# A change to a kernel

A Trainium2 kernel in raw Bass. Each change is traced through the code before it is run; then its result is given, and at the end why.

## The inputs

The reference program's inputs, by name, type and shape:

~~~text
L0_attn_a_x: float32 [2, 1024, 128]
L0_attn_a_Wq: float32 [128, 128]
L0_attn_a_Wk: float32 [128, 128]
L0_attn_a_Wv: float32 [128, 128]
L0_attn_a_Wo: float32 [128, 128]
L0_attn_b_fwd_a_logit: float32 [128]
L0_attn_b_fwd_Wx: float32 [128, 128]
L0_attn_b_fwd_bx: float32 [128]
L0_attn_b_fwd_Wgx: float32 [128, 128]
L0_attn_b_fwd_bgx: float32 [128]
L0_attn_b_fwd_Wga: float32 [128, 128]
L0_attn_b_fwd_bga: float32 [128]
L0_attn_b_fwd_Wo: float32 [128, 128]
L0_attn_b_fwd_bo: float32 [128]
L0_attn_b_bwd_a_logit: float32 [128]
L0_attn_b_bwd_Wx: float32 [128, 128]
L0_attn_b_bwd_bx: float32 [128]
L0_attn_b_bwd_Wgx: float32 [128, 128]
L0_attn_b_bwd_bgx: float32 [128]
L0_attn_b_bwd_Wga: float32 [128, 128]
L0_attn_b_bwd_bga: float32 [128]
L0_attn_b_bwd_Wo: float32 [128, 128]
L0_attn_b_bwd_bo: float32 [128]
L0_attn_b_ld_W: float32 [128, 128]
L0_attn_b_ld_b: float32 [128]
L0_ffn_weight: float32 [128, 128]
L0_ffn_alpha: float32 [1]
L0_ffn_bias: float32 [128]
L1_attn_a_Wq: float32 [128, 128]
L1_attn_a_Wk: float32 [128, 128]
L1_attn_a_Wv: float32 [128, 128]
L1_attn_a_Wo: float32 [128, 128]
L1_attn_a_bo: float32 [128]
L1_attn_b_W_query: float32 [16, 128, 8]
L1_attn_b_W_key: float32 [16, 128, 8]
L1_attn_b_W_val: float32 [16, 128, 8]
L1_attn_b_W_out: float32 [16, 8, 128]
L1_ffn_Wg: float32 [128, 8]
L1_ffn_We: float32 [128, 128]
L1_ffn_be: float32 [128]
~~~

## The kernel

This version passes the check below. Parts that the changes do not touch are left out, as marked.

~~~python
from contextlib import ExitStack
import numpy as np
import concourse.bass as bass
from concourse import mybir
ALU = mybir.AluOpType
ACT = mybir.ActivationFunctionType
AX = mybir.AxisListType
F32 = mybir.dt.float32
BF16 = mybir.dt.bfloat16
F16 = mybir.dt.float16
P = 128
B, S = 2, 1024
N = B * S
NC = N // 512
NT = N // P
H, D = 16, 8
NP = 9
R = NP * D
M0 = P - 3
SCALE = float(D) ** -0.5
LN_EPS = 1e-5
DEN_EPS = 1e-8
HALF = 16
QT = P - 1 - 2 * HALF
WT = -(-S // QT)
QW = WT * QT
KW = WT * P
PADW = HALF + QW + HALF + 3
# ... lines 29 to 31 left out
UNITS = B * H
KT = S // P
VC = 3 * D + 1
LO_F = 11 * P // 2
RING_W, RING_F = 4, 4
LEAD = 5
BODY_W = B * RING_W
W_NAMES = ["wq0", "wk0", "wv0", "wo0", "f_x", "f_gx", "f_ga", "f_o", "b_x", "b_gx", "b_ga", "b_o", "ld",
# ... lines 40 to 46 stand in the diff
    with ExitStack() as ctx:
        def sb(name, shape, dt=F32):
            return ctx.enter_context(nc.sbuf_tensor(name, shape, dt))
        def sem(name):
            return ctx.enter_context(nc.semaphore(name))
        q_dram = nc.dram_tensor("q_dram", (P, 3, B * QW), BF16).ap()
        k_dram = nc.dram_tensor("k_dram", (3, P, B * KW), BF16).ap()
        bank = [ctx.enter_context(nc.psum_tensor(f"bank{i}", [P, 512], F32)) for i in range(2)]
        wide = ctx.enter_context(nc.psum_tensor("wide", [P, 6, 512], F32))
        def bk(i):
            return wide[:, i, :] if i < 6 else bank[i - 6][:, :]
        x = sb("x", [P, N])
        xcsq = sb("xcsq", [P, 2 * N])
        xc, sq = xcsq[:, 0:N], xcsq[:, N:2 * N]
        xp = sb("xp", [P, B, PADW])
        W = sb("W", [P, len(W_NAMES), P])
        bias = sb("bias", [P, len(B_NAMES)])
        wgs = sb("wgs", [P, E])
        ident = sb("ident", [P, P])
        identb = sb("identb", [P, P], BF16)
# ... lines 67 to 73 stand in the diff
        maskq = sb("maskq", [P, WT, P], BF16)
        maskk = sb("maskk", [P, WT, QT], BF16)
# ... lines 76 to 82 stand in the diff
        eas = sb("eas", [P, 4])
        big = sb("big", [P, 7 * N])
        xwin = big[:, 0:B * KW].rearrange("p (b t k) -> p b t k", b=B, t=WT)
        kf = big[:, B * KW:2 * B * KW]
        V = sb("V", [P, B * WT, H, D + 1])
# ... lines 88 to 90 left out
        pt = big[:, o:o + 4 * 1056].rearrange("p (n c) -> p n c", n=4)
        aT = sq
        pth = big[:, o:o + 4 * 1056].bitcast(BF16).rearrange("p (n c two) -> p n c two", n=4, two=2)[:, :, :, 1]
# ... lines 94 to 99 stand in the diff
        Kw, Qw = (a[:, :].rearrange("p (n c) -> p n c", n=RING_W) for a in (Ks, Qs))
        Kf, Qf = (a[:, 0:RING_F * S].rearrange("p (n c) -> p n c", n=RING_F) for a in (Ks, Qs))
        mx = sb("mx", [P, 2, KT, 2])
# ... lines 103 to 106 left out
        num = sb("num", [P, 2, WT, D])
# ... lines 108 to 110 left out
        q0m = sb("q0m", [P, B, H])
        s0 = big[0:H, o:o + B * WT * P].rearrange("p (b t k) -> p b t k", b=B, t=WT)
        s0s = sb("s0s", [H, B, 4])
        s0t = sb("s0t", [P, B, WT, H])
        o0 = sb("o0", [H, B, H, D + 1])
        o0s = sb("o0s", [H, B, D + 1])
        z0 = sb("z0", [H, B, H, D])
        q0x = sb("q0x", [H, B, 3])
# ... lines 119 to 123 left out
        me = sb("me", [P, NT, E])
        mw = sb("mw", [P, NT, E])
        moh = sb("moh", [P, NT * E])
        mloc = sb("mloc", [P, NT, E])
        mt1 = sb("mt1", [P, E, NT])
        mt2 = sb("mt2", [P, E, NT])
# ... lines 130 to 142 stand in the diff
        part_act = sem("part_act")
        part_dve = sem("part_dve")
        qk_out = [sem(f"qk_out{i}") for i in range(2)]
        v_mm, v_out = sem("v_mm"), sem("v_out")
        v_dve = sem("v_dve")
        lo_pool, lo_dve = sem("lo_pool"), sem("lo_dve")
        q0_copied, kf_done, q0_max = sem("q0_copied"), sem("kf_done"), sem("q0_max")
        aug_w = [sem(f"aug_w{i}") for i in range(RING_W)]
        aug_f = [sem(f"aug_f{i}") for i in range(RING_F)]
        mrow_w = [sem(f"mrow_w{i}") for i in range(RING_W)]
        mrow_f = [sem(f"mrow_f{i}") for i in range(RING_F)]
        st_ready = sem("st_ready")
        exp_done = sem("exp_done")
        sm_ready, sm_read = sem("sm_ready"), sem("sm_read")
        nm_ready = sem("nm_ready")
        mt_ready = sem("mt_ready")
        split_act = sem("split_act")
        split_dve = sem("split_dve")
        pv_steps = sem("pv_steps")
        evac = sem("evac")
        g0 = sem("g0")
        g0v = sem("g0v")
        g0a = sem("g0a")
        at_mm, at_out, o_mm = sem("at_mm"), sem("at_out"), sem("o_mm")
        f_mm = sem("f_mm")
        r_pe, r_act, r_dve, r_pool = sem("r_pe"), sem("r_act"), sem("r_dve"), sem("r_pool")
        m_pe, m_act, m_dve, m_y = sem("m_pe"), sem("m_act"), sem("m_dve"), sem("m_y")
        stored = sem("stored")
        def w(name):
            return W[:, WI[name], :]
        def bcol(name):
            return bias[:, BI[name]:BI[name] + 1]
        def xch(t, c):
            return t[:, 512 * c:512 * c + 512]
        def xn(c):
            b, o = c // 2, HALF + 512 * (c % 2)
            return xp[:, b, o:o + 512]
        def xnt(t):
            b, o = t // KT, HALF + P * (t % KT)
            return xp[:, b, o:o + P]
        QCH = [(b, t, min(5, WT - t)) for b in range(B) for t in range(0, WT, 5)]
        KCH = [(b, t, min(4, WT - t)) for b in range(B) for t in range(0, WT, 4)]
        def qk_chunks(layer):
            if layer == 0:
                for b, t, n in QCH:
                    yield 0, xp[:, b, HALF + t * QT:HALF + (t + n) * QT], n * QT, b * QW + t * QT
                for b, t, n in KCH:
                    yield 1, xwin[:, b, t:t + n, :], n * P, b * KW + t * P
            else:
                for i in range(2):
                    for c in range(NC):
                        yield i, xn(c), 512, 512 * c
# ... lines 195 to 197 left out
        V_BASE = [0, len(VCH[0]), len(VCH[0]) + NC, len(VCH[0]) + 2 * NC]
        AT_BASE = [0, len(QCH), len(QCH) + NC]
        ST_BASE = [0, UNITS, UNITS + UNITS * KT]
# ... lines 201 to 217 stand in the diff
            def store_parts(layer):
                for n, (i, _, cols, at) in enumerate(qk_chunks(layer), QK_BASE[layer]):
                    sp.wait_ge(part_dve, 2 * n + 2)
                    dst = (k_dram[:, :, at:at + cols].rearrange("a p c -> p a c") if i
                           else q_dram[:, :, at:at + cols])
                    sp.dma_start(dst, parts[:, n % 2, :, 0:cols]).then_inc(qk_out[n % 2], 16)
            def parts_stored(layer):
                n = QK_BASE[layer + 1]
                sp.wait_ge(qk_out[0], 16 * ((n + 1) // 2))
                sp.wait_ge(qk_out[1], 16 * (n // 2))
            def load_operands(q, k, h, qcols, kcols, loaded):
                w = q.shape[1]
                rows = q_dram[bass.ds(h * D, D), :, qcols:qcols + w].rearrange("d i t -> (d i) t")
                sp.dma_start(q[0:R, :], rows.unsqueeze(0).broadcast_to((3, 3 * D, w))).then_inc(loaded, 16)
                w = k.shape[1]
                for j in range(3):
                    rows = k_dram[j, bass.ds(h * D, D), kcols:kcols + w]
                    sp.dma_start(k[j * 24:j * 24 + 24, :],
                                 rows.unsqueeze(1).broadcast_to((D, 3, w))).then_inc(loaded, 16)
            def place_maximum(g, q, n, qt, slot, rows):
                sp.wait_ge(split_dve, 2 * g + 4)
                for i in range(3):
                    sp.dma_start(q[M0 + i:M0 + i + 1, slot, 0:n * qt], mp[0:n, slot, i, 0:qt]).then_inc(rows, 16)
            def windowed_attention():
# ... lines 242 to 249 left out
                def head(i, j, last):
                    h = i * RING_W + j
                    if not last:
                        sp.wait_ge(st_ready, B * h + B)
# ... lines 254 to 256 left out
                with sp.Fori(0, H // RING_W - 1) as i:
                    for j in range(RING_W):
                        head(i, j, False)
                for j in range(RING_W):
                    head(H // RING_W - 1, j, True)
            def full_attention(layer):
                def load(h, b, slot):
                    load_operands(Qf[:, slot, :], Kf[:, slot, :], h, b * S, b * S, aug_f[slot])
# ... lines 265 to 269 left out
                def slot(i, j, last):
# ... lines 271 to 273 left out
                    if not last:
                        sp.wait_ge(st_ready, ST_BASE[layer] + (s + 1) * KT)
                        load(i * (RING_F // B) + (RING_F + j) // B, j % B, j)
                with sp.Fori(0, UNITS // RING_F - 1) as i:
                    for j in range(RING_F):
# ... lines 279 to 291 stand in the diff
            for c in range(NC):
                sp.wait_ge(x_new, NC * (nst - 1) + c + 1)
                sp.dma_start(out[:, 512 * c:512 * c + 512], xch(x, c)).then_inc(stored, 16)
            sp.wait_ge(stored, 16 * NC)
        @block.gpsimd
        def _(pool):
# ... lines 298 to 318 stand in the diff
            select(maskq[:, :, 0:P - 1], ALU.is_gt, NEG, -HALF, [[QT, WT], [1, P - 1]], 0)
            select(maskq[:, :, 0:P - 1], ALU.is_gt, NEG, S + HALF, [[-QT, WT], [-1, P - 1]], 0)
            step(pool.memset(maskk[:, :, :], 0.0))
            select(maskk[:, :, :], ALU.is_ge, NEG, 0, [[0, WT], [-1, QT]], 1)
            select(maskk[:, :, :], ALU.is_ge, NEG, 2 * HALF, [[0, WT], [1, QT]], -1)
# ... lines 324 to 346 stand in the diff
            if nst > 0:
                with pool.Fori(0, UNITS // BODY_W) as i:
                    for j in range(BODY_W):
# ... lines 350 to 356 left out
                            remainder(j % 4, LO_F)
        @block.tensor
        def _(pe):
# ... lines 360 to 383 stand in the diff
            def project_qkv(layer):
                pe.wait_ge(xn_ready, NC * ({0: 0, 1: 4, 2: 6}[layer] + 1))
                if layer == 0:
                    pe.wait_ge(win_ready, 3)
                wn = ("wq%d" % layer, "wk%d" % layer)
                for n, (i, mov, cols, _) in enumerate(qk_chunks(layer), QK_BASE[layer]):
                    if n >= 2:
                        pe.wait_ge(part_dve, 2 * (n - 2) + 2)
                    mm(bk(n % 2)[:, 0:cols], w(wn[i]), mov).then_inc(qk_mm, 1)
                for g, (t0, k) in enumerate(VCH[layer], V_BASE[layer]):
                    if g >= 2:
                        pe.wait_ge(v_dve, 2 * g - 2)
                    for y in range(k):
                        t = t0 + y
                        lhs = xwin[:, t // WT, t % WT, :] if layer == 0 else xnt(t)
# ... lines 399 to 404 stand in the diff
                for b in range(B):
                    for t in range(0, WT, 5):
                        k = min(5, WT - t)
                        cols = kf[:, b * KW + t * P:b * KW + (t + k) * P].rearrange("p (t k) -> p t k", k=P)
                        ins = mm(bk(3 * b + t // 5)[0:H, 0:k * QT].rearrange("p (t k) -> p t k", k=QT),
                                 q0m[:, b, :], cols[:, :, HALF:HALF + QT])
                    ins.then_inc(g0, 1)
                pe.wait_ge(g0a, 2)
                for b in range(B):
                    for t in range(WT):
                        ins = nc.tensor.transpose(bk(6)[:, (b * WT + t) * H:(b * WT + t + 1) * H],
                                                  s0[:, b, t, :], ident[0:H, 0:H])
                ins.then_inc(g0, 1)
                pe.wait_ge(g0v, 4)
                for b in range(B):
                    for t in range(WT):
                        ins = mm(bk(7)[0:H, 160 * b:160 * b + H * (D + 1)], s0t[:, b, t, :],
                                 V[:, b * WT + t, :, :].rearrange("p h d -> p (h d)"),
# ... lines 423 to 425 left out
                for b in range(B):
                    ins = mm(bk(6)[:, 400 + b:401 + b], z0[:, b, :, :].rearrange("p h d -> p (h d)"),
                             ones[0:H, 0:1])
# ... lines 429 to 434 stand in the diff
                    k0, q0 = j % B * KW, j % B * QW
                    for t in range(0, WT, 4):
                        k = min(4, WT - t)
                        mm(bk(t // 4)[0:QT, 0:k * P], identb[0:QT, 0:QT],
                           maskq[0:QT, t:t + k, :].rearrange("p t k -> p (t k)"))
                        for y in range(t, t + k):
                            ins = mm(bk(t // 4)[0:QT, (y - t) * P:(y - t + 1) * P],
# ... lines 442 to 445 left out
                def turn(h, slot):
                    pe.wait_ge(sm_read, B * h + B + 1)
                    pe.wait_ge(split_dve, 2 * h + 1)
                    nc.tensor.transpose(bk(7)[0:B * WT, 0:QT], nm[0:QT, slot, :],
                                        ident[0:QT, 0:QT]).then_inc(mt_ready, 1)
                def scores(u, j):
                    pe.wait_ge(exp_done, u + 1)
                    k0, q0 = j % B * KW, j % B * QW
                    for t in range(0, WT, 5):
                        k = min(5, WT - t)
                        mm(bk(3 + t // 5)[:, 0:k * QT], identb[:, :],
# ... lines 457 to 501 left out
            def full_attention(layer):
# ... lines 503 to 511 left out
                def turn(u, j):
                    pe.wait_ge(nm_ready, u0 - UNITS + u + 1)
                    pe.wait_ge(split_dve, 2 * (G_BASE[layer] + u) + 1)
                    nc.tensor.transpose(bk(7)[0:KT, 0:P], nm[:, j, 0:KT], ident[:, :]).then_inc(mt_ready, 1)
# ... lines 516 to 566 left out
            def project_out(layer):
# ... lines 568 to 571 left out
                for n, (t, k, q) in enumerate(chunks):
                    if n >= 2:
                        pe.wait_ge(at_out, n0 + n - 1)
                    for y in range(k):
                        ins = nc.tensor.transpose(bk(n % 2)[:, y * q:(y + 1) * q], A[0:q, t + y, :], ident[0:q, 0:q])
                    ins.then_inc(at_mm, 1)
                pe.wait_ge(at_out, n0 + len(chunks))
# ... lines 579 to 585 stand in the diff
                    pe.wait_ge(xn_ready, NC * (1 + 2 * k) + c + 1)
                    mm(bk(4 + c), tern[:, :], xn(c)).then_inc(f_mm, 1)
            def recurrent():
                pe.wait_ge(xn_ready, NC * 3)
                n = 0
                for d in range(2):
                    p = "fb"[d]
                    for c in range(NC):
# ... lines 594 to 597 left out
                        mm(bk(c), w(p + "_x"), rg[:, 0, 512 * c:512 * c + 512]).then_inc(r_pe, 1)
                    for c in range(NC):
# ... lines 600 to 603 left out
                        mm(bk(4 + 2 * (n % 2)), w(p + "_gx"), u).then_inc(r_pe, 1)
                        mm(bk(5 + 2 * (n % 2)), w(p + "_ga"), u).then_inc(r_pe, 1)
                        n += 1
                pe.wait_ge(r_dve, R_SCAN)
                for c in range(NC):
                    mm(bk(c), w("f_o"), rg[:, 1, 512 * c:512 * c + 512], stop=False)
                    mm(bk(c), w("b_o"), rg[:, 2, 512 * c:512 * c + 512], start=False).then_inc(r_pe, 1)
                for c in range(NC):
                    pe.wait_ge(r_act, R_GELU2 + c + 1)
                    mm(bk(4 + c), w("ld"), rb[:, 0, 512 * c:512 * c + 512]).then_inc(r_pe, 1)
            def moe(k):
                pe.wait_ge(xn_ready, NC * (6 + 2 * k))
                for t in range(NT):
                    ins = mm(bk(0)[:, t * E:(t + 1) * E], xnt(t), wgs[:, :])
# ... lines 618 to 640 stand in the diff
                if stage in (1, 3):
                    ffn(stage // 2)
                if stage == 2:
# ... lines 644 to 649 left out
                    moe(stage // 2 - 2)
        @block.scalar
        def _(act):
# ... lines 653 to 663 stand in the diff
                    for b in range(B):
                        act.copy(xwin[:, b, :, P - 1:P],
                                 xp[:, b, HALF:HALF + 1].unsqueeze(1).broadcast_to((P, WT, 1))).then_inc(win_ready, 1)
                for n, (i, _, cols, at) in enumerate(qk_chunks(layer), QK_BASE[layer]):
# ... lines 668 to 671 left out
                    if layer == 0 and i == 1:
                        fn(kf[:, at:at + cols], bk(n % 2)[:, 0:cols], ACT.Copy).then_inc(kf_done, 1)
                    elif layer == 0 and at % QW == 0:
                        fn(q0f[:, at // QW:at // QW + 1], bk(n % 2)[:, 0:1], ACT.Copy).then_inc(q0_copied, 1)
                    fn(o[:, 0, :], bk(n % 2)[:, 0:cols], ACT.Copy).then_inc(part_act, 1)
                    act.wait_ge(part_dve, 2 * n + 1)
                    fn(o[:, 1, :], res[:, n % 2, 0:cols], ACT.Copy).then_inc(part_act, 1)
                for g, (t0, k) in enumerate(VCH[layer], V_BASE[layer]):
                    act.wait_ge(v_mm, g + 1)
                    src = bk(2 + g % 2)[:, 0:k * P].rearrange("p (t h d) -> p t h d", t=k, h=H)
                    if layer == 0:
                        fn(V[:, t0:t0 + k, :, 0:D], src, ACT.Copy)
                    fn(Vb[:, t0:t0 + k, :, 0:D], src, ACT.Copy).then_inc(v_out, 1)
                    act.wait_ge(v_dve, 2 * g + 1)
                    fn(Vb[:, t0:t0 + k, :, D:2 * D],
                       res[:, g % 2, 0:k * P].rearrange("p (t h d) -> p t h d", t=k, h=H), ACT.Copy).then_inc(v_out, 1)
# ... lines 688 to 699 left out
            def split_part(g, rows, cols, j, step):
                o = mp[0:rows, j, step, 0:cols]
                if step == 0:
                    act.wait_ge(mt_ready, g + 1)
                    fn(o, bk(7)[0:rows, 0:cols], ACT.Copy).then_inc(split_act, 1)
                else:
                    act.wait_ge(split_dve, 2 * g + 3)
                    fn(o, mres[0:rows, j % 2, 0:cols], ACT.Copy).then_inc(split_act, 1)
            def windowed_attention():
                act.wait_ge(g0v, 15)
                act.drain().then_inc(exp_done, 1)
# ... lines 711 to 713 left out
                def unit(i, j, last):
# ... lines 715 to 719 left out
                    fn(pt[:, j % 4, 10 * QT:11 * QT], wide[:, 5, 0:QT], ACT.Exp, scale=SCALE).then_inc(exp_done, 1)
# ... lines 721 to 747 left out
            def project_out(layer):
                n0 = AT_BASE[layer]
                if layer == 0:
                    for n, (b, t, k) in enumerate(QCH):
                        act.wait_ge(at_mm, n0 + n + 1)
                        c = min(k * QT, S - t * QT)
                        fn(aT[:, b * S + t * QT:b * S + t * QT + c], bk(n % 2)[:, 0:c], ACT.Copy).then_inc(at_out, 1)
                else:
                    for c in range(NC):
                        act.wait_ge(at_mm, n0 + c + 1)
                        fn(xch(aT, c), bk(c % 2), ACT.Copy).then_inc(at_out, 1)
            def recurrent():
                def r(ins):
                    ins.then_inc(r_act, 1)
# ... lines 762 to 767 stand in the diff
                        act.wait_ge(r_pe, 3 * NC * d + c + 1)
                        r(fn(rg[:, 1 + d, 512 * c:512 * c + 512], bk(c), ACT.Identity, bias=bcol(p + "_bx")))
                    for c in range(NC):
                        k = 2 * ((NC * d + c) % 2)
                        act.wait_ge(r_pe, 3 * NC * d + NC + 2 * c + 2)
                        r(fn(rb[:, 0, 512 * (NC * d + c):512 * (NC * d + c) + 512], bk(4 + k), ACT.Sigmoid, bias=bcol(p + "_bgx")))
                        r(fn(rb[:, 1, 512 * (NC * d + c):512 * (NC * d + c) + 512], bk(5 + k), ACT.Sigmoid, bias=bcol(p + "_bga")))
                for d in range(2):
                    for c in range(NC):
                        at = 512 * (NC * d + c)
                        act.wait_ge(r_dve, 2 * (NC * d + c) + 1)
                        r(fn(rc[:, at:at + 512], rb[:, 1, at:at + 512], ACT.Square))
                        act.wait_ge(r_act, R_SQ + 2 * (NC * d + c) + 1)
                        r(fn(rc[:, at:at + 512], rc[:, at:at + 512], ACT.Sqrt, scale=-1.0, bias=ones[:, 0:1]))
                for c in range(NC):
                    act.wait_ge(r_pe, 6 * NC + c + 1)
                    act.wait_ge(r_dve, R_HB)
                    r(fn(rg[:, 0, 512 * c:512 * c + 512], bk(c), ACT.Identity, scale=0.5, bias=eas[:, 3:4]))
                for c in range(NC):
                    act.wait_ge(r_dve, R_HB + c + 1)
                    r(fn(rb[:, 0, 512 * c:512 * c + 512], rg[:, 0, 512 * c:512 * c + 512], ACT.Gelu_apprx_tanh))
            def moe(k):
# ... lines 790 to 801 stand in the diff
                    project_qkv(0)
                    query_zero()
                    windowed_attention()
# ... lines 805 to 810 left out
                    project_out(stage // 2 - 1)
                if stage == 5 or stage == 7:
                    moe(stage // 2 - 2)
        @block.vector
# ... lines 815 to 832 stand in the diff
                dve.wait_ge(tw_sum, 1)
                nc.vector.tensor_scalar(ts_[:, 1:2], bk(6)[:, 0:1], 1.0 / (P * P), 0.7,
                                        ALU.mult, ALU.mult).then_inc(tw, 1)
                dve.wait_ge(tw, 2)
                nc.vector.tensor_scalar(ts_[:, 2:3], ts_[:, 1:2], -1.0, None, ALU.mult).then_inc(tw, 1)
                dve.wait_ge(tw, 3)
                nc.vector.tensor_scalar(tg[:, 0, :], w("tern"), ts_[:, 1:2], bcol("alpha"), ALU.is_gt, ALU.mult)
                nc.vector.tensor_scalar(tg[:, 1, :], w("tern"), ts_[:, 2:3], bcol("alpha"), ALU.is_lt,
                                        ALU.mult).then_inc(tw, 1)
                dve.wait_ge(tw, 4)
                tt(tern[:, :], tg[:, 0, :], tg[:, 1, :], ALU.subtract).then_inc(tw, 1)
            def project_qkv(layer):
                if layer == 0:
                    for b in range(B):
                        dve.wait_ge(xn_ready, NC)
                        for t in range(WT):
                            ins = nc.vector.tensor_copy(xwin[:, b, t, 0:P - 1], xp[:, b, QT * t:QT * t + P - 1])
                    ins.then_inc(win_ready, 1)
                for n, (i, _, cols, _) in enumerate(qk_chunks(layer), QK_BASE[layer]):
                    src, o, r = bk(n % 2)[:, 0:cols], parts[:, n % 2, :, 0:cols], res[:, n % 2, 0:cols]
                    dve.wait_ge(part_act, 2 * n + 1)
                    tt(r, src, o[:, 0, :], ALU.subtract).then_inc(part_dve, 1)
                    dve.wait_ge(part_act, 2 * n + 2)
                    tt(o[:, 2, :], r, o[:, 1, :], ALU.subtract).then_inc(part_dve, 1)
                for g, (t0, k) in enumerate(VCH[layer], V_BASE[layer]):
                    v = Vb[:, t0:t0 + k, :, :]
                    src = bk(2 + g % 2)[:, 0:k * P].rearrange("p (t h d) -> p t h d", t=k, h=H)
                    r = res[:, g % 2, 0:k * P].rearrange("p (t h d) -> p t h d", t=k, h=H)
                    dve.wait_ge(v_out, 2 * g + 1)
                    tt(r, src, v[:, :, :, 0:D], ALU.subtract).then_inc(v_dve, 1)
                    dve.wait_ge(v_out, 2 * g + 2)
# ... lines 864 to 869 stand in the diff
                for b in range(B):
                    dve.wait_ge(g0, b + 1)
                    for t in range(0, WT, 5):
                        c = min(5 * QT, S - t * QT)
                        ins = nc.vector.tensor_reduce(q0x[:, b, t // 5:t // 5 + 1],
                                                      bk(3 * b + t // 5)[0:H, 0:c], AX.X, ALU.max)
# ... lines 876 to 879 left out
                    nc.vector.tensor_scalar(s0s[:, b, 1:2], s0s[:, b, 0:1], -SCALE, None, ALU.mult).then_inc(g0v, 1)
                dve.wait_ge(g0, 3)
                nc.vector.tensor_copy(s0t[:, :, :, :].rearrange("p b t h -> p (b t h)"),
                                      bk(6)[:, 0:B * WT * H]).then_inc(g0v, 1)
                dve.wait_ge(g0, 4)
                k = 4
                for b in range(B):
                    tt(o0[:, b, :, :], bk(7)[0:H, 160 * b:160 * b + H * (D + 1)].rearrange("p (h d) -> p h d", h=H),
                       hmaskT[:, :, :], ALU.mult).then_inc(g0v, 1)
                    dve.wait_ge(g0v, k + 1)
                    nc.vector.tensor_reduce(o0s[:, b, :], o0[:, b, :, :].rearrange("p h d -> p d h"), AX.X,
                                            ALU.add).then_inc(g0v, 1)
                    dve.wait_ge(g0v, k + 2)
                    nc.vector.reciprocal(s0s[:, b, 2:3], o0s[:, b, D:D + 1]).then_inc(g0v, 1)
                    dve.wait_ge(g0v, k + 3)
                    nc.vector.tensor_scalar(o0s[:, b, 0:D], o0s[:, b, 0:D], s0s[:, b, 2:3], None,
                                            ALU.mult).then_inc(g0v, 1)
                    dve.wait_ge(g0v, k + 4)
                    tt(z0[:, b, :, :], hmaskT[:, :, 0:D], o0s[:, b, 0:D].unsqueeze(1).broadcast_to((H, H, D)),
                       ALU.mult).then_inc(g0v, 1)
# ... lines 900 to 902 left out
            def split_maximum(g, rows, cols, j, step):
                src, o, r = bk(7)[0:rows, 0:cols], mp[0:rows, j, :, 0:cols], mres[0:rows, j % 2, 0:cols]
                if step == 0:
                    dve.wait_ge(split_act, 2 * g + 1)
                    tt(r, src, o[:, 0, :], ALU.subtract).then_inc(split_dve, 1)
                else:
                    dve.wait_ge(split_act, 2 * g + 2)
                    tt(o[:, 2, :], r, o[:, 1, :], ALU.subtract).then_inc(split_dve, 1)
            def remainder(slot, a, b):
                tt(lo[:, slot, a:b], pt[:, slot, a:b], pth[:, slot, a:b], ALU.subtract).then_inc(lo_dve, 1)
            def divide(g, q, tiles, t0, h, eps, y, step):
                if step == 0:
                    src = bk(6)[0:q, 0:tiles * VC].rearrange("p (t d) -> p t d", d=VC)
                    nc.vector.tensor_scalar(den[0:q, y, 0:tiles], src[:, :, 3 * D], eps, None, ALU.add).then_inc(evac, 1)
                    nc.vector.tensor_reduce(num[0:q, y, 0:tiles, :],
                                            src[:, :, 0:3 * D].rearrange("p t (n d) -> p t d n", d=D),
                                            AX.X, ALU.add).then_inc(evac, 1)
                elif step == 1:
                    dve.wait_ge(evac, 4 * g + 5)
                    nc.vector.reciprocal(rden[0:q, y, 0:tiles], den[0:q, y, 0:tiles]).then_inc(evac, 1)
                else:
                    dve.wait_ge(evac, 4 * g + 7)
                    tt(A[0:q, t0:t0 + tiles, bass.ds(h * D, D)], num[0:q, y, 0:tiles, :],
                       rden[0:q, y, 0:tiles].unsqueeze(2).broadcast_to((q, tiles, D)), ALU.mult).then_inc(evac, 1)
            def windowed_attention():
                dve.wait_ge(g0v, 15)
                dve.drain().then_inc(sm_read, 1)
                dve.drain().then_inc(split_dve, 2)
                dve.drain().then_inc(evac, 4)
# ... lines 932 to 1032 left out
            def add_projection(layer, stage):
                if layer == 0:
                    dve.wait_ge(at_out, AT_BASE[1])
                    nc.vector.tensor_copy(aT[:, 0:N].rearrange("p (b s) -> p b s", b=B)[:, :, 0:1],
                                          q0o[:, :].unsqueeze(2)).then_inc(g0v, 1)
# ... lines 1038 to 1047 stand in the diff
                    nc.vector.scalar_tensor_tensor(xch(x, c), bk(4 + c), bcol("ffn_b"), xch(x, c), ALU.add,
                                                   ALU.add).then_inc(x_new, 1)
            def recurrent():
                n = [0]
# ... lines 1052 to 1054 left out
                dve.wait_ge(ea_ready, 2)
                for d in range(2):
                    for c in range(NC):
# ... lines 1058 to 1060 left out
                        r(nc.vector.tensor_scalar(a, a, eas[:, d:d + 1], None, ALU.mult))
                        g = rb[:, 0, at:at + 512]
                        r(tt(g, g, rg[:, 1 + d, 512 * c:512 * c + 512], ALU.mult))
# ... lines 1064 to 1078 left out
                assert n[0] == R_SCAN, n[0]
                r(tt(eas[:, 2:3], bcol("f_bo"), bcol("b_bo"), ALU.add))
                dve.wait_ge(r_dve, n[0])
                r(nc.vector.tensor_scalar(eas[:, 3:4], eas[:, 2:3], 0.5, None, ALU.mult))
                assert n[0] == R_HB
                for c in range(NC):
                    dve.wait_ge(r_act, R_OUT + c + 1)
                    y = rg[:, 0, 512 * c:512 * c + 512]
                    r(tt(y, y, xn(c), ALU.add))
                for c in range(NC):
                    dve.wait_ge(r_pe, 7 * NC + c + 1)
                    y = rb[:, 1, 512 * c:512 * c + 512]
                    r(nc.vector.scalar_tensor_tensor(y, bk(4 + c), bcol("ld_b"), xn(c), ALU.add, ALU.add))
                    dve.wait_ge(r_dve, n[0])
                    tt(xch(x, c), y, xch(x, c), ALU.add).then_inc(x_new, 1)
            def moe(k):
                n = [0]
                def m(ins):
                    n[0] += 1
                    ins.then_inc(m_dve, 1)
                    dve.wait_ge(m_dve, M_DVE * k + n[0])
# ... lines 1100 to 1105 stand in the diff
                dve.wait_ge(m_act, M_ACT * k + 1)
                m(nc.vector.tensor_reduce(mst[:, 1, :], me[:, :, :], AX.X, ALU.add))
                m(nc.vector.reciprocal(mst[:, 2, :], mst[:, 1, :]))
                m(tt(me[:, :, :], me[:, :, :], wide8(mst[:, 2, :]), ALU.mult))
                m(nc.vector.tensor_reduce(mst[:, 3, :], me[:, :, :], AX.X, ALU.max))
                m(tt(mw[:, :, :], me[:, :, :], wide8(mst[:, 3, :]), ALU.is_equal))
                m(tt(mw[:, :, :], mw[:, :, :], rank[:, :, :], ALU.mult))
                m(nc.vector.tensor_reduce(mst[:, 4, :], mw[:, :, :], AX.X, ALU.max))
                onehot = moh[:, :].rearrange("p (t e) -> p t e", e=E)
                m(tt(onehot, mw[:, :, :], wide8(mst[:, 4, :]), ALU.is_equal))
                dve.wait_ge(m_pe, M_PE * k + 7)
                m(nc.vector.tensor_copy(mt1[:, :, :], bk(2)[:, 0:P].rearrange("p (t e) -> p e t", e=E)))
                m(nc.vector.tensor_tensor_scan(mt2[:, :, :].rearrange("p e t -> p (e t)"),
                                               keep[:, :, :].rearrange("p e t -> p (e t)"),
                                               mt1[:, :, :].rearrange("p e t -> p (e t)"), 0.0, ALU.mult, ALU.add))
                m(tt(mt2[:, :, :], mt2[:, :, :], mt1[:, :, :], ALU.subtract))
                m(tt(mloc[:, :, :], bk(1)[:, 0:P].rearrange("p (t e) -> p t e", e=E),
                     mt2[:, :, :].rearrange("p e t -> p t e"), ALU.add))
# ... lines 1124 to 1131 stand in the diff
                    y = xch(xc, c)
                    nc.vector.scalar_tensor_tensor(y, bk(4 + c), bcol("be"), xch(mgb, c), ALU.add,
# ... lines 1134 to 1146 stand in the diff
                if stage in (1, 3):
                    ffn(stage // 2)
                if stage == 2:
# ... lines 1150 to 1172 left out
    bs.update(ld_b=a["L0_attn_b_ld_b"], ffn_b=a["L0_ffn_bias"], bo=a["L1_attn_a_bo"], be=a["L1_ffn_be"],
              alpha=np.repeat(a["L0_ffn_alpha"], P))
# ... lines 1175 to 1186 left out
~~~

## The check

Each version is built for the chip and then run in the instruction-level simulator with its race detector on. The run must end, and the outputs must be finite and agree with the reference within bounds. A version can fail by a data race, a semaphore race, a deadlock, NaN or inf, wrong values, a read of memory that it has not written, or a refusal by the build. The simulator fills memory that was never written with NaN and refuses most reads of bytes that still belong to an earlier tile.

## Change 1, to the kernel above

~~~diff
--- before.py
+++ after.py
@@ -40,7 +40,6 @@
            "tern", "wq1", "wk1", "wv1", "wo1", "wq2", "wk2", "wv2", "wo2", "we"]
 B_NAMES = ["f_a", "f_bx", "f_bgx", "f_bga", "f_bo", "b_a", "b_bx", "b_bgx", "b_bga", "b_bo", "ld_b",
            "ffn_b", "bo", "be", "alpha"]
-C_STEPS = 43
 WI = {n: i for i, n in enumerate(W_NAMES)}
 BI = {n: i for i, n in enumerate(B_NAMES)}
 def build(nc, xT, weights, biases, wg, out, stages=8):
@@ -67,7 +66,6 @@
         ones = sb("ones", [P, P])
         meanw = sb("meanw", [P, P])
         tri = sb("tri", [P, P])
-        sel = sb("sel", [NT, NT, P])
         epsc = sb("epsc", [P, 1])
         keep = sb("keep", [P, E, NT])
         rank = sb("rank", [P, NT, E])
@@ -76,7 +74,6 @@
         hmask = sb("hmask", [P, H])
         hmaskT = sb("hmaskT", [H, H, D + 1])
         ln_s = sb("ln_s", [P, 2, NT])
-        ln_t = sb("ln_t", [NT, P])
         tern = sb("tern", [P, P])
         tg = sb("tg", [P, 2, P])
         ts_ = sb("ts_", [P, 4])
@@ -94,6 +91,7 @@
         lo = kf.bitcast(F16)[:, 0:4 * 1056].rearrange("p (n c) -> p n c", n=4)
         Vb = sb("Vb", [P, B * WT, H, VC], BF16)
         res = sb("res", [P, 2, 512])
+        diag = res[:, :, :].rearrange("p n (t c) -> p n t c", c=P)
         parts = sb("parts", [P, 2, 3, 512], BF16)
         Ks = sb("Ks", [P, RING_W * B * KW], BF16)
         Qs = sb("Qs", [P, RING_W * B * QW], BF16)
@@ -130,13 +128,15 @@
         mst = sb("mst", [P, 6, NT])
         mgate = sb("mgate", [P, NT])
         x_loaded, w_loaded = sem("x_loaded"), sem("w_loaded")
-        c_ready = sem("c_ready")
+        c_steps = sem("c_steps")
+        ln_const, win_const, moe_const = sem("ln_const"), sem("win_const"), sem("moe_const")
+        q0_const = sem("q0_const")
         tw = sem("tw")
         tw_sum = sem("tw_sum")
         ea_ready = sem("ea_ready")
         x_new = sem("x_new")
         ln_mean, ln_cent, ln_sq, ln_var = sem("ln_mean"), sem("ln_cent"), sem("ln_sq"), sem("ln_var")
-        ln_std, ln_rstd, ln_rT, ln_rTs = sem("ln_std"), sem("ln_rstd"), sem("ln_rT"), sem("ln_rTs")
+        ln_std, ln_rstd, ln_diag = sem("ln_std"), sem("ln_rstd"), sem("ln_diag")
         ln_b, xn_ready = sem("ln_b"), sem("xn_ready")
         win_ready = sem("win_ready")
         qk_mm = sem("qk_mm")
@@ -201,17 +201,20 @@
         SM_BASE = [0, UNITS, UNITS + UNITS * KT * 2]
         G_BASE = [0, H, H + UNITS]
         nst = min(stages, 8)
+        LN_MEAN, LN_STD = (0, 1, 0, 1), (2, 0, 2, 1)
         R_U, R_G = [NC, 4 * NC], [2 * NC, 5 * NC]
         R_SQ = 7 * NC
         R_OUT = R_SQ + 4 * NC
         R_GELU2 = R_OUT + NC
         R_SCAN = 6 * NC + 2 * B
         R_HB = R_SCAN + 2
-        M_PE, M_ACT, M_DVE = 3 * NC, 1 + NC, 18
+        M_PE, M_ACT, M_DVE = 3 + 2 * NC, 1 + NC, 17 + NC
         block = ctx.enter_context(nc.Block())
         @block.sync
         def _(sp):
-            sp.dma_start(x[:, :], xT).then_inc(x_loaded, 16)
+            for c in range(NC):
+                sp.dma_start(xch(x, c), xT[:, 512 * c:512 * c + 512]).then_inc(x_loaded, 16)
+                sp.wait_ge(x_loaded, 16 * (c + 1))
             sp.dma_start(W[:, :, :], weights).then_inc(w_loaded, 16)
             sp.dma_start(bias[:, :], biases).then_inc(w_loaded, 16)
             sp.dma_start(wgs[:, :], wg).then_inc(w_loaded, 16)
@@ -279,13 +282,13 @@
                         slot(i, j, False)
                 for j in range(RING_F):
                     slot(UNITS // RING_F - 1, j, True)
-            sp.wait_ge(c_ready, C_STEPS)
             for stage in range(nst):
                 if stage in (0, 4, 6):
                     layer = {0: 0, 4: 1, 6: 2}[stage]
                     store_parts(layer)
                     parts_stored(layer)
                     if layer == 0:
+                        sp.wait_ge(win_const, 1)
                         windowed_attention()
                     else:
                         full_attention(layer)
@@ -298,21 +301,32 @@
             n = [0]
             def step(ins):
                 n[0] += 1
-                ins.then_inc(c_ready, 1)
-                pool.wait_ge(c_ready, n[0])
+                ins.then_inc(c_steps, 1)
+                pool.wait_ge(c_steps, n[0])
             def select(v, op, fill, base, pattern, cm):
                 step(pool.affine_select(out=v, in_=v, compare_op=op, fill=fill, base=base, pattern=pattern,
                                         channel_multiplier=cm))
-            step(pool.memset(ones[:, :], 1.0))
             step(pool.memset(meanw[:, :], 1.0 / P))
             step(pool.memset(epsc[:, :], LN_EPS))
-            step(pool.memset(xp[:, :, :], 0.0))
+            step(pool.memset(ones[:, :], 1.0))
             step(pool.memset(ident[:, :], 0.0))
             select(ident[:, :], ALU.not_equal, 1.0, 0, [[-1, P]], 1)
+            step(pool.memset(xp[:, :, 0:HALF], 0.0))
+            step(pool.memset(xp[:, :, HALF + S:PADW], 0.0))
+            pool.drain().then_inc(ln_const, 1)
+            step(pool.memset(V[:, :, :, D:D + 1], 1.0))
+            step(pool.memset(Vb[:, :, :, 3 * D:VC], 1.0))
+            step(pool.memset(hmask[:, :], 1.0))
+            select(hmask[:, :], ALU.is_ge, 0.0, 0, [[-D, H]], 1)
+            select(hmask[:, :], ALU.is_ge, 0.0, D - 1, [[D, H]], -1)
+            step(pool.memset(hmaskT[:, :, :], 1.0))
+            select(hmaskT[:, :, :], ALU.is_equal, 0.0, 0, [[-1, H], [0, D + 1]], 1)
+            step(pool.memset(s0[:, :, :, :], 0.0))
+            pool.drain().then_inc(q0_const, 1)
+            step(pool.memset(Ks[:, :], 1.0))
+            step(pool.memset(Qs[:, :], 0.0))
             step(pool.memset(identb[:, :], 0.0))
             select(identb[:, :], ALU.not_equal, 1.0, 0, [[-1, P]], 1)
-            step(pool.memset(sel[:, :, :], 0.0))
-            select(sel[:, :, :], ALU.not_equal, 1.0, 0, [[-1, NT], [0, P]], 1)
             step(pool.memset(maskq[:, :, :], 0.0))
             select(maskq[:, :, 0:P - 1], ALU.is_ge, NEG, 0, [[0, WT], [1, P - 1]], -1)
             select(maskq[:, :, 0:P - 1], ALU.is_ge, NEG, 2 * HALF, [[0, WT], [-1, P - 1]], 1)
@@ -324,23 +338,14 @@
             select(maskk[:, :, :], ALU.is_gt, NEG, -HALF, [[QT, WT], [0, QT]], 1)
             select(maskk[:, :, :], ALU.is_gt, NEG, S + HALF, [[-QT, WT], [0, QT]], -1)
             select(maskk[:, :, :], ALU.is_gt, 0.0, P - 1, [[0, WT], [0, QT]], -1)
-            step(pool.memset(Ks[:, :], 1.0))
-            step(pool.memset(Qs[:, :], 0.0))
-            step(pool.memset(V[:, :, :, D:D + 1], 1.0))
-            step(pool.memset(Vb[:, :, :, 3 * D:VC], 1.0))
-            step(pool.memset(s0[:, :, :, :], 0.0))
+            pool.drain().then_inc(win_const, 1)
             step(pool.memset(tri[:, :], 1.0))
             select(tri[:, :], ALU.is_ge, 0.0, 0, [[1, P]], -1)
             step(pool.memset(keep[:, :, :], 1.0))
             step(pool.memset(keep[:, :, 0:1], 0.0))
             for e in range(E):
                 step(pool.memset(rank[:, :, e:e + 1], float(E - e)))
-            step(pool.memset(hmask[:, :], 1.0))
-            select(hmask[:, :], ALU.is_ge, 0.0, 0, [[-D, H]], 1)
-            select(hmask[:, :], ALU.is_ge, 0.0, D - 1, [[D, H]], -1)
-            step(pool.memset(hmaskT[:, :, :], 1.0))
-            select(hmaskT[:, :, :], ALU.is_equal, 0.0, 0, [[-1, H], [0, D + 1]], 1)
-            assert n[0] == C_STEPS, n[0]
+            pool.drain().then_inc(moe_const, 1)
             def remainder(slot, cols):
                 pool.tensor_tensor(lo[:, slot, 0:cols], pt[:, slot, 0:cols], pth[:, slot, 0:cols],
                                    ALU.subtract).then_inc(lo_pool, 1)
@@ -360,24 +365,31 @@
             def mm(o, l, r, start=True, stop=True, **kw):
                 return nc.tensor.matmul(o, l, r, start=start, stop=stop, **kw)
             def layernorm(k):
-                if k == 0:
-                    pe.wait_ge(x_loaded, 16)
-                else:
-                    pe.wait_ge(x_new, NC * k)
-                for c in range(NC):
-                    mm(bk(c), meanw[:, :], xch(x, c)).then_inc(ln_mean, 1)
-                for c in range(NC):
+                def mean(c):
+                    if k == 0:
+                        pe.wait_ge(x_loaded, 16 * (c + 1))
+                    else:
+                        pe.wait_ge(x_new, NC * (k - 1) + c + 1)
+                    if c >= 2:
+                        pe.wait_ge(ln_cent, NC * k + c - 1)
+                    mm(bk(LN_MEAN[c]), meanw[:, :], xch(x, c)).then_inc(ln_mean, 1)
+                def variance(c):
                     pe.wait_ge(ln_sq, NC * k + c + 1)
+                    if c:
+                        pe.wait_ge(ln_std, NC * k + c)
                     for t in range(4 * c, 4 * c + 4):
-                        ins = mm(bk(4)[:, t:t + 1], sq[:, P * t:P * t + P], meanw[:, 0:1])
-                ins.then_inc(ln_var, 1)
-                pe.wait_ge(ln_rstd, k + 1)
-                nc.tensor.transpose(bk(5)[0:NT, 0:P], ln_s[:, 1, :], ident[:, :]).then_inc(ln_rT, 1)
-                pe.wait_ge(ln_rTs, k + 1)
-                for t in range(NT):
-                    ins = mm(bk(t // 4)[:, P * (t % 4):P * (t % 4) + P], sel[:, t, :], ln_t[:, :])
-                    if t % 4 == 3:
-                        ins.then_inc(ln_b, 1)
+                        ins = mm(bk(3)[:, t:t + 1], sq[:, P * t:P * t + P], meanw[:, 0:1])
+                    ins.then_inc(ln_var, 1)
+                def spread(c):
+                    pe.wait_ge(ln_diag, NC * k + c + 1)
+                    if c == 2:
+                        pe.wait_ge(xn_ready, NC * k + 1)
+                    mm(bk(LN_STD[c]), ones[:, :], res[:, c % 2, :]).then_inc(ln_b, 1)
+                if k == 6:
+                    pe.wait_ge(m_act, M_ACT)
+                for step, c in ((mean, 0), (mean, 1), (variance, 0), (mean, 2), (variance, 1), (spread, 0),
+                                (mean, 3), (variance, 2), (spread, 1), (variance, 3), (spread, 2), (spread, 3)):
+                    step(c)
             def ternary():
                 pe.wait_ge(tw, 1)
                 mm(bk(6)[:, 0:1], ones[:, :], ts_[:, 0:1]).then_inc(tw_sum, 1)
@@ -399,6 +411,7 @@
                         ins = mm(bk(2 + g % 2)[:, y * P:(y + 1) * P], lhs, w("wv%d" % layer))
                     ins.then_inc(v_mm, 1)
             def query_zero():
+                pe.wait_ge(q0_const, 1)
                 pe.wait_ge(g0v, 1)
                 pe.wait_ge(v_dve, 2 * V_BASE[1])
                 pe.wait_ge(part_dve, 2 * QK_BASE[1])
@@ -429,6 +442,7 @@
                 ins.then_inc(g0, 1)
             def windowed_attention():
                 pe.wait_ge(g0v, 15)
+                pe.wait_ge(win_const, 1)
                 pe.drain().then_inc(pv_steps, 4)
                 def maxima(u, j):
                     pe.wait_ge(sm_read, u + 1)
@@ -579,7 +593,7 @@
                 if layer == 0:
                     pe.wait_ge(g0v, 16)
                 for c in range(NC):
-                    mm(bk(2 + c), w("wo%d" % layer), xch(aT, c)).then_inc(o_mm, 1)
+                    mm(bk(4 + c), w("wo%d" % layer), xch(aT, c)).then_inc(o_mm, 1)
             def ffn(k):
                 pe.wait_ge(tw, 5)
                 for c in range(NC):
@@ -618,23 +632,20 @@
                 ins.then_inc(m_pe, 1)
                 for c in range(NC):
                     mm(bk(4 + c), w("we"), xn(c)).then_inc(m_pe, 1)
+                pe.wait_ge(moe_const, 1)
                 pe.wait_ge(m_dve, M_DVE * k + 10)
                 mm(bk(1)[:, 0:P], tri[:, :], moh[:, :]).then_inc(m_pe, 1)
                 mm(bk(2)[:, 0:P], ones[:, :], moh[:, :]).then_inc(m_pe, 1)
-                pe.wait_ge(m_dve, M_DVE * k + 17)
-                nc.tensor.transpose(bk(3)[0:NT, 0:P], mgate[:, :], ident[:, :]).then_inc(m_pe, 1)
-                pe.wait_ge(m_dve, M_DVE * k + 18)
-                for t in range(NT):
-                    ins = mm(bk(t // 4)[:, P * (t % 4):P * (t % 4) + P], sel[:, t, :], ln_t[:, :])
-                    if t % 4 == 3:
-                        ins.then_inc(m_pe, 1)
-            pe.wait_ge(c_ready, C_STEPS)
-            pe.wait_ge(w_loaded, 48)
-            ternary()
+                for c in range(NC):
+                    pe.wait_ge(m_dve, M_DVE * k + 17 + c + 1)
+                    mm(bk(c), ones[:, :], res[:, c % 2, :]).then_inc(m_pe, 1)
+            pe.wait_ge(ln_const, 1)
             for stage in range(nst):
                 layernorm(stage)
                 if stage == 0:
+                    pe.wait_ge(w_loaded, 48)
                     project_qkv(0)
+                    ternary()
                     query_zero()
                     windowed_attention()
                     project_out(0)
@@ -653,11 +664,16 @@
             def fn(o, i, f, **kw):
                 return nc.scalar.activation(o, i, f, **kw)
             def layernorm(k):
+                def root(c):
+                    act.wait_ge(ln_var, NC * k + c + 1)
+                    fn(ln_s[:, 0, 4 * c:4 * c + 4], bk(3)[:, 4 * c:4 * c + 4], ACT.Sqrt,
+                       bias=epsc[:, 0:1]).then_inc(ln_std, 1)
                 for c in range(NC):
                     act.wait_ge(ln_cent, NC * k + c + 1)
                     fn(xch(sq, c), xch(xc, c), ACT.Square).then_inc(ln_sq, 1)
-                act.wait_ge(ln_var, k + 1)
-                fn(ln_s[:, 0, :], bk(4)[:, 0:NT], ACT.Sqrt, bias=epsc[:, 0:1]).then_inc(ln_std, 1)
+                    if c > 0:
+                        root(c - 1)
+                root(NC - 1)
             def project_qkv(layer):
                 if layer == 0:
                     act.wait_ge(xn_ready, NC)
@@ -762,6 +778,8 @@
                 for c in range(NC):
                     act.wait_ge(xn_ready, NC * 2 + c + 1)
                     r(fn(rg[:, 0, 512 * c:512 * c + 512], xn(c), ACT.Gelu_apprx_tanh))
+                fn(eas[:, 0:1], bcol("f_a"), ACT.Sigmoid).then_inc(ea_ready, 1)
+                fn(eas[:, 1:2], bcol("b_a"), ACT.Sigmoid).then_inc(ea_ready, 1)
                 for d in range(2):
                     p = "fb"[d]
                     for c in range(NC):
@@ -790,12 +808,9 @@
                 act.wait_ge(m_dve, M_DVE * k + 2)
                 fn(me[:, :, :], me[:, :, :], ACT.Exp).then_inc(m_act, 1)
                 for c in range(NC):
-                    act.wait_ge(m_pe, M_PE * k + 8 + c + 1)
+                    act.wait_ge(m_pe, M_PE * k + 7 + c + 1)
                     fn(xch(mgb, c), bk(c), ACT.Copy).then_inc(m_act, 1)
-            act.wait_ge(w_loaded, 48)
-            act.wait_ge(c_ready, C_STEPS)
-            fn(eas[:, 0:1], bcol("f_a"), ACT.Sigmoid).then_inc(ea_ready, 1)
-            fn(eas[:, 1:2], bcol("b_a"), ACT.Sigmoid).then_inc(ea_ready, 1)
+            act.wait_ge(ln_const, 1)
             for stage in range(nst):
                 layernorm(stage)
                 if stage == 0:
@@ -815,18 +830,27 @@
         def _(dve):
             def tt(o, a, b, op):
                 return nc.vector.tensor_tensor(o, a, b, op)
+            def spread(y, column):
+                return tt(diag[:, y, :, :], ident[:, :].unsqueeze(1).broadcast_to((P, 4, P)),
+                          column.unsqueeze(2).broadcast_to((P, 4, P)), ALU.mult)
             def layernorm(k):
-                for c in range(NC):
+                def centre(c):
                     dve.wait_ge(ln_mean, NC * k + c + 1)
-                    tt(xch(xc, c), xch(x, c), bk(c), ALU.subtract).then_inc(ln_cent, 1)
-                dve.wait_ge(ln_std, k + 1)
-                nc.vector.reciprocal(ln_s[:, 1, :], ln_s[:, 0, :]).then_inc(ln_rstd, 1)
-                dve.wait_ge(ln_rT, k + 1)
-                nc.vector.tensor_copy(ln_t[:, :], bk(5)[0:NT, 0:P]).then_inc(ln_rTs, 1)
-                for c in range(NC):
+                    tt(xch(xc, c), xch(x, c), bk(LN_MEAN[c]), ALU.subtract).then_inc(ln_cent, 1)
+                def rstd(c):
+                    dve.wait_ge(ln_std, NC * k + c + 1)
+                    r = ln_s[:, 1, 4 * c:4 * c + 4]
+                    nc.vector.reciprocal(r, ln_s[:, 0, 4 * c:4 * c + 4]).then_inc(ln_rstd, 1)
+                    dve.wait_ge(ln_rstd, NC * k + c + 1)
+                    if c >= 2:
+                        dve.wait_ge(ln_b, NC * k + c - 1)
+                    spread(c % 2, r).then_inc(ln_diag, 1)
+                def normalise(c):
                     dve.wait_ge(ln_b, NC * k + c + 1)
-                    dve.wait_ge(ln_cent, NC * k + c + 1)
-                    tt(xn(c), xch(xc, c), bk(c), ALU.mult).then_inc(xn_ready, 1)
+                    tt(xn(c), xch(xc, c), bk(LN_STD[c]), ALU.mult).then_inc(xn_ready, 1)
+                for step, c in ((centre, 0), (centre, 1), (centre, 2), (rstd, 0), (centre, 3), (rstd, 1),
+                                (normalise, 0), (rstd, 2), (normalise, 1), (rstd, 3), (normalise, 2), (normalise, 3)):
+                    step(c)
             def ternary():
                 nc.vector.tensor_reduce(ts_[:, 0:1], w("tern"), AX.X, ALU.add,
                                         apply_absolute_value=True).then_inc(tw, 1)
@@ -864,6 +888,7 @@
                     tt(v[:, :, :, 2 * D:3 * D], r, v[:, :, :, D:2 * D], ALU.subtract).then_inc(v_dve, 1)
             def query_zero():
                 dve.wait_ge(q0_copied, B)
+                dve.wait_ge(q0_const, 1)
                 for b in range(B):
                     ins = nc.vector.tensor_scalar(q0m[:, b, :], hmask[:, :], q0f[:, b:b + 1], None, ALU.mult)
                 ins.then_inc(g0v, 1)
@@ -1038,10 +1063,10 @@
                 for c in range(NC):
                     dve.wait_ge(o_mm, NC * layer + c + 1)
                     if layer == 1:
-                        nc.vector.scalar_tensor_tensor(xch(x, c), bk(2 + c), bcol("bo"), xch(x, c), ALU.add,
+                        nc.vector.scalar_tensor_tensor(xch(x, c), bk(4 + c), bcol("bo"), xch(x, c), ALU.add,
                                                        ALU.add).then_inc(x_new, 1)
                     else:
-                        tt(xch(x, c), bk(2 + c), xch(x, c), ALU.add).then_inc(x_new, 1)
+                        tt(xch(x, c), bk(4 + c), xch(x, c), ALU.add).then_inc(x_new, 1)
             def ffn(k):
                 for c in range(NC):
                     dve.wait_ge(f_mm, NC * k + c + 1)
@@ -1100,6 +1125,7 @@
                 logits = bk(0)[:, 0:NT * E].rearrange("p (t e) -> p t e", e=E)
                 def wide8(t):
                     return t.unsqueeze(2).broadcast_to((P, NT, E))
+                dve.wait_ge(moe_const, 1)
                 dve.wait_ge(m_pe, M_PE * k + 1)
                 m(nc.vector.tensor_reduce(mst[:, 0, :], logits, AX.X, ALU.max))
                 m(tt(me[:, :, :], logits, wide8(mst[:, 0, :]), ALU.subtract))
@@ -1124,8 +1150,10 @@
                 m(nc.vector.scalar_tensor_tensor(mloc[:, :, :], mloc[:, :, :], float(CAP), onehot, ALU.is_le, ALU.mult))
                 m(nc.vector.tensor_reduce(mst[:, 5, :], mloc[:, :, :], AX.X, ALU.add))
                 m(tt(mgate[:, :], mst[:, 5, :], mst[:, 3, :], ALU.mult))
-                dve.wait_ge(m_pe, M_PE * k + 8)
-                m(nc.vector.tensor_copy(ln_t[:, :], bk(3)[0:NT, 0:P]))
+                for c in range(NC):
+                    if c >= 2:
+                        dve.wait_ge(m_pe, M_PE * k + 7 + c - 1)
+                    m(spread(c % 2, mgate[:, 4 * c:4 * c + 4]))
                 assert n[0] == M_DVE, n[0]
                 for c in range(NC):
                     dve.wait_ge(m_act, M_ACT * k + 2 + c)
@@ -1134,13 +1162,13 @@
                                                    ALU.mult).then_inc(m_y, 1)
                     dve.wait_ge(m_y, NC * k + c + 1)
                     tt(xch(x, c), y, xch(x, c), ALU.add).then_inc(x_new, 1)
-            dve.wait_ge(w_loaded, 48)
-            dve.wait_ge(c_ready, C_STEPS)
-            ternary()
+            dve.wait_ge(ln_const, 1)
             for stage in range(nst):
                 layernorm(stage)
                 if stage == 0:
+                    dve.wait_ge(w_loaded, 48)
                     project_qkv(0)
+                    ternary()
                     query_zero()
                     windowed_attention()
                     add_projection(0, 0)
~~~

### Trace

1. Hunks in order.
- Constants: `C_STEPS`, `sel` and `ln_t` go. `diag` is a view of `res`.
- Semaphores: `c_ready`, `ln_rT`, `ln_rTs` go. `c_steps`, `ln_const`, `win_const`, `moe_const`, `q0_const`, `ln_diag` arrive.
- `LN_MEAN=(0,1,0,1)`, `LN_STD=(2,0,2,1)`, `M_PE=11`, `M_DVE=21`.
- sync: `x` loads in four chunks. The wait for constants moves to `win_const` before windowed attention.
- pool: constants are reordered with four drains. Only the margins of `xp` are cleared.
- tensor: layernorm is pipelined by chunk on banks 0 to 3. `ternary` moves after `project_qkv(0)`. `project_out` uses banks 4 to 7. `moe` spreads gates through `res`.
- scalar: `root(c)` per chunk, `eas` sigmoids inside `recurrent`, gate copies wait at base 7.
- vector: centre, rstd and normalise per chunk, `spread`, `add_projection` reads banks 4 to 7, `moe` counts change.

2. Loads. sync waits `16*(c+1)` after each chunk, so two chunk DMAs never share `x_loaded` in flight. The tensor engine waits 16, 32, 48, 64. The three weight DMAs share `w_loaded`, and every waiter wants the whole 48.

3. Is all of `xp` written? S=1024, QT=95 and WT=11 give QW=1045 and PADW=1080. The memsets cover 0:16 and 1040:1080, and `xn(c)` covers 16:1040. The last window ends at 95*10+127=1077. Covered, and `ln_const` follows the margins.

4. Readers of constants. `meanw`, `epsc`, `ones`, `ident` precede `ln_const`, on which tensor, scalar and vector wait. `hmask`, `hmaskT`, the ones column of `V` and `s0` precede `q0_const`, awaited by tensor and vector in `query_zero`. Scalar's writes of `s0` wait in unprinted lines. The scores they need come after `g0v` 1, which vector raises after `q0_const`. Masks, `identb`, `Ks`, `Qs` and `Vb`'s last column precede `win_const`, awaited by tensor and sync. `tri`, `keep`, `rank` precede `moe_const`, awaited by tensor and vector. The last pool step waits for its own `c_steps` before each drain, so the drain is a completion signal.

5. Can the `s0` memset, now concurrent with projection, hit `xwin` or `kf`? Those occupy `big` columns 0 to 5631 (2*2*1408). The offset `o` is left out. Nothing printed fixes `o`. No failure can be rested on it.

6. Layernorm, run for one stage (counts relative to NC*k).
- tensor: mean0 b0, mean1 b1, variance0 b3 after `ln_sq` 1, mean2 b0 after `ln_cent` 1, variance1 after `ln_sq` 2 and `ln_std` 1, spread0 b2 after `ln_diag` 1, mean3 b1 after `ln_cent` 2, variance2, spread1 b0, variance3, spread2 b2, spread3 b1.
- scalar: square0, square1, root0, square2, root1, square3, root2, root3.
- vector: centre0, 1, 2, rstd0, centre3, rstd1, normalise0, rstd2, normalise1, rstd3, normalise2, 3.
For a cycle: variance1 needs square1 and root0, both free once variance0 is done. spread0 needs rstd0, behind centre2, which needs mean2, already issued. variance2 needs `ln_sq` 3 and `ln_std` 2, given by square2 and root1. spread1 needs rstd1 behind centre3, and mean3 is already issued. spread2 needs rstd2 behind normalise0, which needs `ln_b` 1. spread3 needs rstd3 behind normalise1, which needs `ln_b` 2. It runs through.

7. Banks in that order. spread1 overwrites mean2's bank 0: variance2 already awaited `ln_sq` 3, hence centre2. spread3 overwrites mean3's bank 1: variance3 awaited `ln_sq` 4. spread2 reuses bank 2 after `xn_ready` +1, the read by normalise0. In bank 3, variance(c) waits for `ln_std` c, so root(c-1) has read. The `start` flag clears bits, not earlier columns' data, and no group accumulates there. Per the Trainium skill's PSUM page, a collision is by bank and quadrant, and each pair of accesses here has a semaphore between.

8. The removed `ln_cent` wait in normalise leaves a vector write and vector read of `xc`. The Trainium skill's VectorE page says the DRAIN does not make that safe. Is completion known otherwise? `ln_b` c+1 comes from a matmul after variance(c), which awaited `ln_sq` c+1, which scalar raised after `ln_cent` c+1. The chain closes it. The `reciprocal` to `spread` pair has its own `ln_rstd` wait.

9. `res` slots. rstd2 waits `ln_b` 1 and rstd3 waits `ln_b` 2, so spread0 and spread1 have read. normalise3 waits `ln_b` 4 before projection reuses `res`. Projection's scalar reads of `res` are closed by `part_act` 2n+2 and `v_out` 2g+2. Shape: [P,2,512] to [P,2,4,128]; ones times diag gives out[m,128t+c]=rstd[c,t], matching token order. All operands are fp32 in SBUF and start at partition 0.

10. Early start of the next stage. mean(0) waits only `x_new` of chunk 0, while vector may still read banks 4+c for chunks 1 to 3. Layernorm uses 0 to 3, so they are disjoint. `aT=sq`: square(c) overwrites chunk c only after mean(c) awaited `x_new` c+1, hence `o_mm` c+1. After `recurrent`, each `ld` matmul awaited the gelu, so scalar's reads of banks 0 to 3 are finished. After `moe` at stage 5, scalar's gate copies of banks 2 and 3 could still run; `if k == 6: pe.wait_ge(m_act, M_ACT)` awaits 5, the exp plus four copies. Stage 7's moe has no successor.

11. `project_out` on banks 6 and 7. The last readers are `divide` (bank 6) and `split_part`/`split_maximum` (bank 7). The transposes' opening waits are in omitted lines, but they must follow finished `A`, which follows `divide`. The split reads feed the maximum rows of scores before it. Banks 0 and 1, its transposes, are fully copied at `at_out`.

12. `moe` counts. tensor: 1+4+2+4=11. Vector has 10 through `onehot`, then copy, scan, subtract, add, stt, reduce, gate for 17, then four spreads for 21; the assert holds. tensor waits 18 to 21, scalar waits `m_pe` 8 to 11. Vector's c=2 waits 8 and c=3 waits 9, freeing the `res` slots. Banks 0, 1, 2 were read by steps 2, 14, 11, all before 18.

13. `ternary` after projection: vector raises `tw` 1 after its last V part, tensor likewise reaches its wait after issuing all V products. Bank 6 is read before `tw` 2, which vector awaits before entering `query_zero`; tensor's bank 6 transposes come after `g0v` 1. `ffn` still waits `tw` 5.

14. `eas`: scalar reads `bias` in `recurrent` without its own `w_loaded` wait. It first waits on `xn_ready` of stage 2, raised by vector after its wait for 48. Vector waits `ea_ready` 2 before use. `r_act` is not incremented, so R_ bases stand.

15. Weighing. No step found a fault. The riskiest new access is the mean and variance writes overlapping the previous stage's tail, closed by the bank 4 to 7 move and the `m_act` wait. What stays open is the unseen `o` and a few omitted waits. The version is expected to pass.

Verdict before the run: it passes the check (chance of passing: 85 in 100).

### Result

The version passed the check.

## Why change 1 passed

A near version failed with a data race:

~~~text
PsumBankConflict: PSUM bank conflict (core 0): Activation READ(wide) and the earlier PE WRITE(wide) both use PSUM bank 5, partitions 0-31, and nothing orders them: the earlier instruction is PE instruction #11 and engine Activation is only synchronized with PE instructions through #6.
Prior Instruction I-976 :  PE Matmult out=[dt.float32@wide_set+1543:[[3072, 128], [1, 1]]] in=[dt.float32@meanw_set:[[128, 128], [1, 1]], dt.float32@xcsq_set+2944:[[4096, 128], [1, 128]]] start_tensor_calc=True stop_tensor_calc=True tile_size=(128, 128) tile_position=(0, 0)  update:S[ln_var]++1
[cut]
~~~

From that version to this one:

~~~diff
--- before.py
+++ after.py
@@ -376,4 +376,6 @@
                 def variance(c):
                     pe.wait_ge(ln_sq, NC * k + c + 1)
+                    if c:
+                        pe.wait_ge(ln_std, NC * k + c)
                     for t in range(4 * c, 4 * c + 4):
                         ins = mm(bk(3)[:, t:t + 1], sq[:, P * t:P * t + P], meanw[:, 0:1])
~~~

The most breakable place is the variance pipeline in `bk(3)`. In the old kernel all sixteen columns were written before a single `ln_var` increment and a single `Sqrt`. Now `variance(c)` writes columns 4c to 4c+3 while `root(c-1)` reads the previous four. The columns are disjoint, but they share a bank.

The line that holds is `pe.wait_ge(ln_std, NC * k + c)` under `if c:`. `root(c-1)` raises `ln_std` on its activation, so its read has completed before the next write. The reverse order is held by `act.wait_ge(ln_var, NC * k + c + 1)`.

The near version lacks only that wait. Its message names a PE write at `wide_set+1543`, which is 3*512+7: index 3 of `wide`, column 7, the last column of `variance(1)`. The operand `xcsq_set+2944` is 2048+7*128 and agrees. The Activation reader is cut from the message; it is likely `root(0)`, reading columns 0 to 3. Activation was synchronized with PE only through #6, while the write was #11.

The deciding rule is the skill's PSUM page: different engines must be ordered by bank and quadrant, not by address. The message applies the same rule. The wait also creates no cycle: `root(0)` needs only `variance(0)`, behind `square1`, and both come ahead of the new wait.

The trace in hindsight. The forecast was right. Step 7 decided it: "variance(c) waits for `ln_std` c, so root(c-1) has read" is exactly the line that the near version lacks, and step 6 showed that this wait closes no cycle. The counts 11 and 21, the `m_pe` waits 8 to 11, PADW 1080 and the last window end 1077 all recount correctly.

Step 5 left the offset `o` open, and step 11 rested on omitted waits and a guess about the split reads. Step 4 left scalar's waits for `s0` unseen. The pass settles these for the checker only, not for the chip.

To carry over. When one PSUM evacuation is cut into chunks that stay in one bank, check that each later TensorE write waits for the other engine's read of the earlier chunk, even where the columns are disjoint.
